# Rework of the first and last slots of the attention pipeline: last group projected in half-group units, last tile's softmax steps moved to the vector engine, warm-up matmuls in the tail

A Trainium2 kernel in raw Bass, reviewed for correctness before it was run.

## The reference

~~~python
import numpy as np
import jax
import jax.numpy as jnp
def _softmax(x, axis=-1):
    return jax.nn.softmax(x, axis=axis)
def _gelu(x):
    return jax.nn.gelu(x, approximate=True)
def _silu(x):
    return jax.nn.silu(x)
def _sigmoid(x):
    return jax.nn.sigmoid(x)
def _layernorm(x, axis=-1, eps=1e-05):
    m = jnp.mean(x, axis=axis, keepdims=True)
    v = jnp.var(x, axis=axis, keepdims=True)
    return (x - m) / jnp.sqrt(v + eps)
def _scatter_add(tgt, idx, src, axis=0):
    return tgt.at[idx].add(src)
def _segment_sum(src, seg, n):
    return jax.ops.segment_sum(src, seg, n)
kernel_name = 'mk_adj_resnorm_d1_adj_r2_c26ffe'
def setup_inputs(seed: int=0):
    np.random.seed(seed)
    _w = jnp.asarray
    def _rec_inputs():
        import jax
        import jax.numpy as jnp
        _gk = jax.random.key(seed)
        x = 7.22e-05 + 1 * jax.random.normal(jax.random.fold_in(_gk, 1), (128, 64, 512), jnp.float32)
        _a = jax.random.bernoulli(jax.random.fold_in(_gk, 2), 0.125, (128, 64, 64))
        _a = jnp.logical_or(_a, jnp.eye(64, dtype=bool))
        adj = _a.astype(jnp.int32)
        return (x, adj)
    x, adj = _rec_inputs()
    def _L0_gnn_setup():
        import jax, jax.numpy as jnp
        import numpy as np
        import math
        D_MODEL = 512
        N_HEADS = 16
        D_HEAD = D_MODEL // N_HEADS
        B, S = (4, 1024)
        key = jax.random.key(seed)
        ks = jax.random.split(key, 10)
        x = jax.random.normal(ks[0], (B, S, D_MODEL), dtype=jnp.float32)
        mask = jax.random.randint(ks[1], (B, S, S), 0, 2, dtype=jnp.int32)
        eye = jnp.eye(S, dtype=jnp.int32)[None]
        mask = jnp.maximum(mask, eye)
        std = 1.0 / math.sqrt(D_MODEL)
        Wq = jax.random.normal(ks[2], (D_MODEL, D_MODEL), dtype=jnp.float32) * std
        Wk = jax.random.normal(ks[3], (D_MODEL, D_MODEL), dtype=jnp.float32) * std
        Wv = jax.random.normal(ks[4], (D_MODEL, D_MODEL), dtype=jnp.float32) * std
        Wo = jax.random.normal(ks[5], (D_MODEL, D_MODEL), dtype=jnp.float32) * std
        bq = jnp.zeros((D_MODEL,), dtype=jnp.float32)
        bk = jnp.zeros((D_MODEL,), dtype=jnp.float32)
        bv = jnp.zeros((D_MODEL,), dtype=jnp.float32)
        bo = jnp.zeros((D_MODEL,), dtype=jnp.float32)
        return {'x': x, 'mask': mask, 'Wq': Wq, 'bq': bq, 'Wk': Wk, 'bk': bk, 'Wv': Wv, 'bv': bv, 'Wo': Wo, 'bo': bo}
    _L0_gnn_all = _L0_gnn_setup()
    _L0_gnn_in = {k: v for k, v in _L0_gnn_all.items() if k in ('Wq', 'bq', 'Wk', 'bk', 'Wv', 'bv', 'Wo', 'bo')}
    del _L0_gnn_all
    return {'x': x, 'adj': adj, 'L0_gnn_Wq': _L0_gnn_in['Wq'], 'L0_gnn_bq': _L0_gnn_in['bq'], 'L0_gnn_Wk': _L0_gnn_in['Wk'], 'L0_gnn_bk': _L0_gnn_in['bk'], 'L0_gnn_Wv': _L0_gnn_in['Wv'], 'L0_gnn_bv': _L0_gnn_in['bv'], 'L0_gnn_Wo': _L0_gnn_in['Wo'], 'L0_gnn_bo': _L0_gnn_in['bo']}
def reference(x, adj, L0_gnn_Wq, L0_gnn_bq, L0_gnn_Wk, L0_gnn_bk, L0_gnn_Wv, L0_gnn_bv, L0_gnn_Wo, L0_gnn_bo):
    import jax
    import jax.numpy as jnp
    def _L0_gnn_ref(x, mask, Wq, bq, Wk, bk, Wv, bv, Wo, bo):
        import jax, jax.numpy as jnp
        import numpy as np
        import math
        D_MODEL = 512
        N_HEADS = 16
        D_HEAD = D_MODEL // N_HEADS
        B, S = (4, 1024)
        b, s, _ = x.shape
        scale = 1.0 / math.sqrt(D_HEAD)
        def heads(t):
            return t.reshape(b, s, N_HEADS, D_HEAD).transpose(0, 2, 1, 3)
        q = heads(x @ Wq + bq)
        k = heads(x @ Wk + bk)
        v = heads(x @ Wv + bv)
        scores = jnp.einsum('bhqd,bhkd->bhqk', q, k) * scale
        scores = jnp.where(mask[:, None] == 0, -jnp.inf, scores)
        attn = jax.nn.softmax(scores, axis=-1)
        out = jnp.einsum('bhqk,bhkd->bhqd', attn, v)
        out = out.transpose(0, 2, 1, 3).reshape(b, s, D_MODEL)
        return out @ Wo + bo
    x = _layernorm(x + _L0_gnn_ref(x, adj, L0_gnn_Wq, L0_gnn_bq, L0_gnn_Wk, L0_gnn_bk, L0_gnn_Wv, L0_gnn_bv, L0_gnn_Wo, L0_gnn_bo), axis=-1)
    return x
_drawn_inputs = setup_inputs
def setup_inputs(seed=0):
    import zlib
    import numpy as np
    out = dict(_drawn_inputs(seed))
    spreads = {'L0_gnn_bq': (0.0, 0.1),
     'L0_gnn_bk': (0.0, 0.1),
     'L0_gnn_bv': (0.0, 0.1),
     'L0_gnn_bo': (0.0, 0.1)}
    factors = {}
    for name, (base, spread) in spreads.items():
        noise = np.random.default_rng([zlib.crc32(name.encode()), seed]).standard_normal(out[name].shape)
        drawn = base * np.exp(spread * noise) if base else spread * noise
        out[name] = jnp.asarray(drawn.astype(out[name].dtype))
    for name, factor in factors.items():
        out[name] = (out[name] * factor).astype(out[name].dtype)
    return out
~~~

## The kernel before

This version passed the check below.

~~~python
from contextlib import ExitStack
import concourse.bass as bass
from concourse import mybir
F32 = mybir.dt.float32
F32R = mybir.dt.float32r
I32 = mybir.dt.int32
ALU = mybir.AluOpType
ACT = mybir.ActivationFunctionType
AX_X = mybir.AxisListType.X
P = 128
GRAPHS, NODES, D = 128, 64, 512
HEADS = 16
DH = D // HEADS
KC = D // P
HC = P // DH
SQ = 32
TILES = GRAPHS * NODES // P
GT = 4
GROUPS = TILES // GT
SCALE = float(DH) ** -0.5
EPS = 1e-5
MASKED = -3.0e38
DMA = 16
LOOP = 2 * GT
START = [("k", 0), ("q", 2), ("k", 1), ("q", 3), ("k", 2), ("k", 3)]
WARM_UP = 9
def wait_for(eng, sem, count):
    if not isinstance(count, int) or count > 0:
        eng.wait_ge(sem, count)
def attention_kernel(nc, xt_dram, x_dram, adj_dram, w_dram, b_dram, out_dram):
    ctx = ExitStack()
    with ctx:
        def sb(name, shape, dt=F32):
            return ctx.enter_context(nc.sbuf_tensor(name, shape, dt))
        def sem(name):
            return ctx.enter_context(nc.semaphore(name))
        w_hi = [sb(f"w{n}_hi", [P, KC, D], F32R) for n in "qkvo"]
        w_lo = [sb(f"w{n}_lo", [P, KC, D], F32R) for n in "qkvo"]
        x_raw = sb("x_raw", [P, 2, KC, D])
        x_hi = sb("x_hi", [P, 2, KC, D], F32R)
        x_lo = sb("x_lo", [P, 2, KC, D], F32R)
        qt = sb("qt", [P, 2, KC, D])
        kt = sb("kt", [P, 2, KC, D])
        v = sb("v", [P, 2, D])
        row = sb("row", [P, 4, D])
        soft = sb("soft", [P, 2, HEADS * NODES])
        pt = sb("pt", [P, HEADS, NODES])
        ot_hi = sb("ot_hi", [P, KC, P], F32R)
        ot_lo = sb("ot_lo", [P, KC, P], F32R)
        adj = sb("adj", [P, 2, GT, NODES], I32)
        bias = sb("bias", [P, 2, GT, NODES])
        bq = sb("bq", [P, KC])
        bk = sb("bk", [P, KC])
        bv = sb("bv", [P, D])
        bo = sb("bo", [P, D])
        top = sb("top", [P, 2, HEADS])
        total = sb("total", [P, 2, HEADS])
        inverse = sb("inverse", [P, 2, HEADS])
        stats = sb("stats", [P, 2, 6])
        moments = sb("moments", [P, 2, 2])
        shifted = sb("shifted", [P, 2, 1])
        rstd = sb("rstd", [P, 2, 1])
        eps = sb("eps", [P, 1])
        minus_half = sb("minus_half", [P, 1])
        psum_s = ctx.enter_context(nc.psum_tensor("psum_s", [P, 4, D], F32))
        psum_o = ctx.enter_context(nc.psum_tensor("psum_o", [P, 2, D], F32))
        psum_v = ctx.enter_context(nc.psum_tensor("psum_v", [P, D], F32))
        psum_k = ctx.enter_context(nc.psum_tensor("psum_k", [P, D], F32))
        psum_y, psum_q = psum_o[:, 0], psum_o[:, 1]
        wq_in = [sem(f"wq_in{n}") for n in range(KC)]
        wk_in = [sem(f"wk_in{n}") for n in range(KC)]
        x0_in = [sem(f"x0_in{n}") for n in range(KC)]
        w_in = {2: sem("wv_in"), 3: sem("wo_in")}
        b_in = sem("b_in")
        x_in = [sem("x_in0"), sem("x_in1")]
        adj_in = [sem("adj_in0"), sem("adj_in1")]
        row_in = [sem(f"row_in{n}") for n in range(4)]
        stored = [sem(f"stored{n}") for n in range(4)]
        w_hi_done = sem("w_hi_done")
        w_lo_done = sem("w_lo_done")
        const_done, warm_done = sem("const_done"), sem("warm_done")
        x_hi_done = sem("x_hi_done")
        x_lo_done = sem("x_lo_done")
        q_proj, k_proj = sem("q_proj"), sem("k_proj")
        q_done, k_done = sem("q_done"), sem("k_done")
        bias_done = sem("bias_done")
        v_proj, v_done = sem("v_proj"), sem("v_done")
        scored = sem("scored")
        masked = sem("masked")
        topped = sem("topped")
        centred = sem("centred")
        exped = sem("exped")
        summed = sem("summed")
        inverted = sem("inverted")
        normed = sem("normed")
        squares_done = sem("squares_done")
        pt_done = sem("pt_done")
        mixed = sem("mixed")
        ot_hi_done = sem("ot_hi_done")
        ot_lo_done = sem("ot_lo_done")
        y_proj = sem("y_proj")
        row_biased = sem("row_biased")
        row_added = sem("row_added")
        row_stats = sem("row_stats")
        row_moments = sem("row_moments")
        row_shifted = sem("row_shifted")
        row_rstd = sem("row_rstd")
        row_done = sem("row_done")
        pe_went_on, dve_went_on, pool_went_on = sem("pe_went_on"), sem("dve_went_on"), sem("pool_went_on")
        w_raw = [qt[:, 1], kt[:, 1], row[:, :, :], soft[:, :, :].rearrange("p a (c n) -> p (a c) n", n=D)]
        def by_head(ap):
            return ap.rearrange("p (h k) -> p h k", k=NODES)
        def run_slots(eng, slot, peeled):
            for c in range(GT):
                slot(0, c)
            with eng.Fori(0, (GROUPS - 1 - peeled) // 2) as i:
                for c in range(GT, GT + LOOP):
                    slot(i, c)
            for c in range(TILES - peeled * GT, TILES + 2):
                slot(0, c)
        block = ctx.enter_context(nc.Block())
        @block.sync
        def _(sp):
            def load_x(i, c):
                g, buf = 2 * i + c // GT, c // GT % 2
                sp.dma_start(x_raw[:, buf], xt_dram[g]).then_inc(x_in[buf], DMA)
            def load_adj(i, c):
                g, buf = 2 * i + c // GT, c // GT % 2
                sp.dma_start(adj[:, buf], adj_dram[g]).then_inc(adj_in[buf], DMA)
            def load_row(i, c):
                if c >= 4:
                    sp.wait_ge(stored[c % 4], DMA * (2 * i + c // 4))
                sp.dma_start(row[:, c % 4], x_dram[8 * i + c]).then_inc(row_in[c % 4], DMA)
            for kc in range(KC):
                sp.dma_start(w_raw[0][:, kc, :], w_dram[0][:, kc, :]).then_inc(wq_in[kc], DMA)
                sp.dma_start(x_raw[:, 0, kc, :], xt_dram[0, :, kc, :]).then_inc(x0_in[kc], DMA)
            for kc in range(KC):
                sp.dma_start(w_raw[1][:, kc, :], w_dram[1][:, kc, :]).then_inc(wk_in[kc], DMA)
            for dst, src in zip((bq, bk, bv, bo), b_dram):
                sp.dma_start(dst[:, :], src).then_inc(b_in, DMA)
            sp.dma_start(w_raw[2], w_dram[2]).then_inc(w_in[2], DMA)
            load_adj(0, 0)
            load_x(0, GT)
            sp.dma_start(w_raw[3], w_dram[3]).then_inc(w_in[3], DMA)
            sp.wait_ge(x_hi_done, KC)
            sp.wait_ge(x_lo_done, KC)
            load_x(0, 2 * GT)
            sp.wait_ge(w_hi_done, 3 * KC)
            sp.wait_ge(w_lo_done, 3 * KC)
            load_row(0, 0)
            def slot(i, c):
                T = 8 * i + c
                if c % GT == 0 and c < TILES - GT:
                    wait_for(sp, bias_done, 2 * i + c // GT)
                    load_adj(i, c + GT)
                if c % GT == 0 and c < TILES - 3 * GT:
                    sp.wait_ge(x_hi_done, T + 2 * GT)
                    sp.wait_ge(x_lo_done, T + 2 * GT)
                    load_x(i, c + 3 * GT)
                if c < TILES - 1:
                    load_row(i, c + 1)
                if c >= 2:
                    sp.wait_ge(row_done, T - 1)
                    sp.dma_start(out_dram[T - 2], row[:, (c - 2) % 4]).then_inc(stored[(c - 2) % 4], DMA)
            run_slots(sp, slot, 3)
            for n in range(4):
                sp.wait_ge(stored[n], DMA * TILES // 4)
        @block.tensor
        def _(pe):
            def split_matmul(out, kc, left_hi, left_lo, right_hi, right_lo):
                nc.tensor.matmul(out, left_hi, right_hi, start=kc == 0, stop=False)
                nc.tensor.matmul(out, left_hi, right_lo, start=False, stop=False)
                return nc.tensor.matmul(out, left_lo, right_hi, start=False, stop=kc == KC - 1)
            def project_v(i, c, kc):
                T, buf, at = 8 * i + c, c // GT % 2, slice(c % GT * P, (c % GT + 1) * P)
                if kc == 0:
                    if c == 0:
                        pe.wait_ge(k_done, KC)
                        pe.wait_ge(w_hi_done, 3 * KC)
                        pe.wait_ge(w_lo_done, 3 * KC)
                    wait_for(pe, v_done, T)
                last = split_matmul(psum_v[:, :], kc, x_hi[:, buf, kc, at], x_lo[:, buf, kc, at],
                                    w_hi[2][:, kc, :], w_lo[2][:, kc, :])
                if kc == KC - 1:
                    last.then_inc(v_proj, 1)
            def project_q_chunk(i, c, kc, bank):
                buf, m = c // GT % 2, slice(c % GT * P, (c % GT + 1) * P)
                return split_matmul(bank, kc, w_hi[0][:, kc, m], w_lo[0][:, kc, m],
                                    x_hi[:, buf, kc, :], x_lo[:, buf, kc, :])
            def project_q(i, c):
                J = 8 * i + c
                if c < 2 * GT:
                    pe.wait_ge(q_done, c)
                if c % GT == 0:
                    pe.wait_ge(x_hi_done, J + GT)
                    pe.wait_ge(x_lo_done, J + GT)
                for kc in range(KC):
                    last = project_q_chunk(i, c, kc, psum_q)
                last.then_inc(q_proj, 1)
            def project_k(i, c, bank=psum_k[:, :]):
                J, buf, m = 8 * i + c, c // GT % 2, slice(c % GT * P, (c % GT + 1) * P)
                wait_for(pe, k_done, J)
                if c % GT == 0 and c > 0:
                    pe.wait_ge(x_hi_done, J + GT)
                    pe.wait_ge(x_lo_done, J + GT)
                for kc in range(KC):
                    if c == 0:
                        pe.wait_ge(w_hi_done, KC + kc + 1)
                        pe.wait_ge(w_lo_done, KC + kc + 1)
                    last = split_matmul(bank, kc, w_hi[1][:, kc, m], w_lo[1][:, kc, m],
                                        x_hi[:, buf, kc, :], x_lo[:, buf, kc, :])
                last.then_inc(k_proj, 1)
            def score(i, c, kc):
                T, buf, t = 8 * i + c, c // GT % 2, c % GT
                if t == 0:
                    pe.wait_ge(q_done, T + kc + 1)
                    pe.wait_ge(k_done, T + kc + 1)
                if kc == 0:
                    wait_for(pe, masked, T)
                for graph in range(2):
                    rows = slice(t * P + graph * NODES, t * P + (graph + 1) * NODES)
                    for r in range(HC):
                        f = slice(r * DH, (r + 1) * DH)
                        last = nc.tensor.matmul(
                            psum_s[graph * NODES:(graph + 1) * NODES, r, kc * NODES:(kc + 1) * NODES],
                            qt[f, buf, kc, rows], kt[f, buf, kc, rows], start=True, stop=True)
                if kc == KC - 1:
                    last.then_inc(scored, 1)
            def mix(i, c):
                T = 8 * i + c
                pe.wait_ge(pt_done, T + 1)
                pe.wait_ge(v_done, T + 1)
                wait_for(pe, row_added, T)
                pe.wait_ge(q_done, min(T + GT + 1, TILES) if isinstance(i, int) else T + GT + 1)
                pe.sem_inc(pe_went_on, 1)
                for kc in range(KC):
                    for r in range(HC):
                        h = kc * HC + r
                        for graph in range(2):
                            keys = slice(graph * NODES, (graph + 1) * NODES)
                            last = nc.tensor.matmul(
                                psum_o[r * DH:(r + 1) * DH, graph, kc * NODES:(kc + 1) * NODES],
                                v[keys, c % 2, h * DH:(h + 1) * DH], pt[keys, r * KC + kc, :],
                                start=True, stop=True)
                last.then_inc(mixed, 1)
            def project_out(i, c):
                T = 8 * i + c
                pe.wait_ge(ot_hi_done, T + 1)
                pe.wait_ge(ot_lo_done, T + 1)
                if c == 0:
                    pe.wait_ge(w_hi_done, 4 * KC)
                    pe.wait_ge(w_lo_done, 4 * KC)
                for kc in range(KC):
                    last = split_matmul(psum_y, kc, ot_hi[:, kc, :], ot_lo[:, kc, :],
                                        w_hi[3][:, kc, :], w_lo[3][:, kc, :])
                last.then_inc(y_proj, 1)
            def slot(i, c):
                if c < TILES:
                    score(i, c, 0)
                    score(i, c, 1)
                    score(i, c, 2)
                    project_v(i, c, 0)
                    project_v(i, c, 1)
                    score(i, c, 3)
                if 2 <= c <= TILES:
                    mix(i, c - 1)
                if c < TILES:
                    project_v(i, c, 2)
                    project_v(i, c, 3)
                if c < TILES - GT:
                    project_k(i, c + GT)
                if c == 1:
                    mix(i, 0)
                if 1 <= c <= TILES:
                    project_out(i, c - 1)
                if c < TILES - GT:
                    project_q(i, c + GT)
            pe.wait_ge(warm_done, 1)
            for _ in range(WARM_UP):
                nc.tensor.matmul(psum_v[:, :], w_hi[3][:, 0, 0:P], w_hi[3][:, 0, :], start=True, stop=True)
            for kc in range(KC):
                pe.wait_ge(w_hi_done, kc + 1)
                pe.wait_ge(w_lo_done, kc + 1)
                pe.wait_ge(x_hi_done, kc + 1)
                pe.wait_ge(x_lo_done, kc + 1)
                first = project_q_chunk(0, 0, kc, psum_q)
                second = project_q_chunk(0, 1, kc, psum_y)
            first.then_inc(q_proj, 1)
            second.then_inc(q_proj, 1)
            for project, c in START:
                if project == "q":
                    project_q(0, c)
                elif c < 3:
                    project_k(0, c)
                else:
                    project_k(0, c, psum_v[:, :])
            run_slots(pe, slot, 1)
        @block.scalar
        def _(act):
            def split_x(i, c):
                buf, t = c // GT % 2, c % GT
                if t == 0:
                    act.wait_ge(x_in[buf], DMA * (i + c // GT // 2 + (1 if buf else 0)))
                    if c >= 2 * GT:
                        act.wait_ge(q_proj, 8 * i + c - GT)
                if c >= 2 * GT:
                    act.wait_ge(v_proj, 8 * i + c - 2 * GT + 1)
                rows = slice(t * P, (t + 1) * P)
                nc.scalar.copy(x_hi[:, buf, :, rows], x_raw[:, buf, :, rows]).then_inc(x_hi_done, 1)
            def read_q(i, c, bank=psum_q):
                J, buf, m = 8 * i + c, c // GT % 2, c % GT
                act.wait_ge(q_proj, J + 1)
                if c >= 2 * GT:
                    act.wait_ge(scored, J - m - GT)
                nc.scalar.activation(qt[:, buf, m, :], bank, ACT.Identity,
                                     bias=bq[:, m:m + 1], scale=1.0).then_inc(q_done, 1)
            def read_k(i, c, bank=psum_k[:, :]):
                J, buf, m = 8 * i + c, c // GT % 2, c % GT
                act.wait_ge(k_proj, J + 1)
                if c >= 2 * GT:
                    act.wait_ge(scored, J - m - GT)
                nc.scalar.activation(kt[:, buf, m, :], bank, ACT.Identity,
                                     bias=bk[:, m:m + 1], scale=1.0).then_inc(k_done, 1)
            def exp(i, c):
                T = 8 * i + c
                act.wait_ge(centred, T + 1)
                nc.scalar.activation(soft[:, c % 2, :], soft[:, c % 2, :], ACT.Exp,
                                     scale=SCALE).then_inc(exped, 1)
            def read_ot(i, c):
                T = 8 * i + c
                act.wait_ge(mixed, T + 1)
                wait_for(act, y_proj, T)
                nc.scalar.copy(ot_hi[:, :, :].rearrange("p c (b q) -> p b c q", b=2),
                               psum_o[:, :, 0:KC * NODES].rearrange("p b (c q) -> p b c q", q=NODES)
                               ).then_inc(ot_hi_done, 1)
            def slot(i, c):
                if 1 <= c <= TILES:
                    read_ot(i, c - 1)
                if c < TILES - 2 * GT:
                    split_x(i, c + 2 * GT)
                if c < TILES:
                    exp(i, c)
                if c < TILES - GT:
                    read_k(i, c + GT)
                    read_q(i, c + GT)
            def split_w(n, kc):
                if n == 0:
                    act.wait_ge(wq_in[kc], DMA)
                elif n == 1:
                    act.wait_ge(wk_in[kc], DMA)
                elif kc == 0:
                    act.wait_ge(w_in[n], DMA)
                nc.scalar.copy(w_hi[n][:, kc, :], w_raw[n][:, kc, :]).then_inc(w_hi_done, 1)
            for kc in range(KC):
                split_w(0, kc)
                act.wait_ge(x0_in[kc], DMA)
                nc.scalar.copy(x_hi[:, 0, kc, :], x_raw[:, 0, kc, :]).then_inc(x_hi_done, 1)
            for kc in range(KC):
                split_w(1, kc)
            act.wait_ge(b_in, DMA * 4)
            read_q(0, 0)
            read_q(0, 1, psum_y)
            for n, (project, c) in enumerate(START):
                if project == "q":
                    read_q(0, c)
                elif c < 3:
                    read_k(0, c)
                else:
                    read_k(0, c, psum_v[:, :])
                for part in (n % 2 * 2, n % 2 * 2 + 1):
                    if n < 2:
                        split_w(2, part)
                    elif n < 4:
                        split_x(0, GT + part)
                    else:
                        split_w(3, part)
            run_slots(act, slot, 3)
        @block.vector
        def _(dve):
            def split_x(i, c):
                buf, rows = c // GT % 2, slice(c % GT * P, (c % GT + 1) * P)
                dve.wait_ge(x_hi_done, 8 * i + c + 1)
                nc.vector.tensor_tensor(x_lo[:, buf, :, rows], x_raw[:, buf, :, rows],
                                        x_hi[:, buf, :, rows].bitcast(F32), ALU.subtract).then_inc(x_lo_done, 1)
            def read_v(i, c):
                T = 8 * i + c
                dve.wait_ge(v_proj, T + 1)
                wait_for(dve, mixed, T - 1)
                nc.vector.tensor_tensor(v[:, c % 2, :], psum_v[:, :], bv[:, :], ALU.add).then_inc(v_done, 1)
            def mask(i, c):
                T = 8 * i + c
                if c % GT == 0:
                    dve.wait_ge(bias_done, 2 * i + c // GT + 1)
                dve.wait_ge(scored, T + 1)
                wait_for(dve, pt_done, T - 1)
                nc.vector.tensor_tensor(
                    soft[:, c % 2, :].rearrange("p (r c k) -> p r c k", r=HC, k=NODES),
                    psum_s[:, :, 0:KC * NODES].rearrange("p r (c k) -> p r c k", k=NODES),
                    bias[:, c // GT % 2, c % GT, :].unsqueeze(1).unsqueeze(1).to_broadcast([P, HC, KC, NODES]),
                    ALU.add).then_inc(masked, 1)
                dve.wait_ge(masked, T + 1)
                nc.vector.tensor_reduce(top[:, c % 2, :], by_head(soft[:, c % 2, :]), AX_X,
                                        ALU.max).then_inc(topped, 1)
            def transpose(i, c):
                T = 8 * i + c
                dve.wait_ge(normed, T + 1)
                wait_for(dve, mixed, T)
                nc.vector.transpose(pt[:, :, :].rearrange("p h q -> p (h q)"),
                                    soft[:, c % 2, :]).then_inc(squares_done, 1)
                dve.wait_ge(squares_done, T + 1)
                for q0 in range(0, P, SQ):
                    half = q0 // SQ % 2
                    k0 = q0 + SQ * (1 - 2 * half)
                    keys = slice((1 - half) * SQ, (2 - half) * SQ)
                    queries = slice(half * SQ, (half + 1) * SQ)
                    last = nc.vector.transpose(pt[k0:k0 + SQ, :, queries],
                                               by_head(soft[q0:q0 + SQ, c % 2, :])[:, :, keys])
                last.then_inc(pt_done, 1)
            def sum_up(i, c):
                T = 8 * i + c
                dve.wait_ge(exped, T + 1)
                nc.vector.tensor_reduce(total[:, c % 2, :], by_head(soft[:, c % 2, :]), AX_X,
                                        ALU.add).then_inc(summed, 1)
                dve.wait_ge(summed, T + 1)
                nc.vector.reciprocal(inverse[:, c % 2, :], total[:, c % 2, :]).then_inc(inverted, 1)
            def split_ot(i, c):
                T = 8 * i + c
                dve.wait_ge(ot_hi_done, T + 1)
                wait_for(dve, y_proj, T)
                nc.vector.tensor_tensor(
                    ot_lo[:, :, :].rearrange("p c (b q) -> p b c q", b=2),
                    psum_o[:, :, 0:KC * NODES].rearrange("p b (c q) -> p b c q", q=NODES),
                    ot_hi[:, :, :].rearrange("p c (b q) -> p b c q", b=2).bitcast(F32),
                    ALU.subtract).then_inc(ot_lo_done, 1)
            def add_row(i, c):
                T = 8 * i + c
                dve.wait_ge(y_proj, T + 1)
                dve.wait_ge(row_biased, T + 1)
                nc.vector.tensor_tensor(row[:, c % 4, :], psum_y, row[:, c % 4, :],
                                        ALU.add).then_inc(row_added, 1)
                dve.wait_ge(row_added, T + 1)
                nc.vector.bn_stats(stats[:, c % 2, :], row[:, c % 4, :]).then_inc(row_stats, 1)
                dve.wait_ge(row_stats, T + 1)
                dve.sem_inc(dve_went_on, 1)
                nc.vector.bn_aggr(moments[:, c % 2, :], stats[:, c % 2, :]).then_inc(row_moments, 1)
            def norm_row(i, c):
                T = 8 * i + c
                dve.wait_ge(row_rstd, T + 1)
                nc.vector.tensor_scalar(row[:, c % 4, :], row[:, c % 4, :], moments[:, c % 2, 0:1],
                                        rstd[:, c % 2, :], ALU.subtract, ALU.mult).then_inc(row_done, 1)
            def slot(i, c):
                if c < TILES:
                    mask(i, c)
                if 1 <= c <= TILES:
                    split_ot(i, c - 1)
                if c < TILES:
                    read_v(i, c)
                if c >= 2:
                    norm_row(i, c - 2)
                if c < TILES - 2 * GT:
                    split_x(i, c + 2 * GT)
                if c < TILES:
                    sum_up(i, c)
                if 1 <= c <= TILES:
                    add_row(i, c - 1)
                if c < TILES:
                    transpose(i, c)
            def split_w(n, kc):
                dve.wait_ge(w_hi_done, n * KC + kc + 1)
                nc.vector.tensor_tensor(w_lo[n][:, kc, :], w_raw[n][:, kc, :],
                                        w_hi[n][:, kc, :].bitcast(F32), ALU.subtract).then_inc(w_lo_done, 1)
            nc.vector.memset(w_hi[3][:, 0, :].bitcast(F32), 0.0).then_inc(warm_done, 1)
            for kc in range(KC):
                split_w(0, kc)
                dve.wait_ge(x_hi_done, kc + 1)
                nc.vector.tensor_tensor(x_lo[:, 0, kc, :], x_raw[:, 0, kc, :],
                                        x_hi[:, 0, kc, :].bitcast(F32), ALU.subtract).then_inc(x_lo_done, 1)
            for n in (1, 2):
                for kc in range(KC):
                    split_w(n, kc)
            dve.wait_ge(b_in, DMA * 4)
            for c in range(GT, 2 * GT):
                split_x(0, c)
            for kc in range(KC):
                split_w(3, kc)
            dve.wait_ge(w_lo_done, 4 * KC)
            run_slots(dve, slot, 3)
        @block.gpsimd
        def _(pool):
            def make_bias(i, c):
                g, buf = 2 * i + c // GT, c // GT % 2
                pool.wait_ge(adj_in[buf], DMA * (i + c // GT // 2 + 1))
                if c >= 2 * GT:
                    pool.wait_ge(masked, 4 * g - GT)
                pool.sem_inc(pool_went_on, 1)
                nc.gpsimd.tensor_scalar(bias[:, buf], adj[:, buf], 0.0, MASKED, ALU.is_equal,
                                        ALU.mult).then_inc(bias_done, 1)
            def add_bo(i, c):
                T = 8 * i + c
                pool.wait_ge(row_in[c % 4], DMA * (2 * i + c // 4 + 1))
                nc.gpsimd.tensor_tensor(row[:, c % 4, :], row[:, c % 4, :], bo[:, :],
                                        ALU.add).then_inc(row_biased, 1)
            def centre(i, c):
                T = 8 * i + c
                pool.wait_ge(topped, T + 1)
                nc.gpsimd.tensor_tensor(by_head(soft[:, c % 2, :]), by_head(soft[:, c % 2, :]),
                                        top[:, c % 2, :].unsqueeze(2).to_broadcast([P, HEADS, NODES]),
                                        ALU.subtract).then_inc(centred, 1)
            def norm(i, c):
                T = 8 * i + c
                pool.wait_ge(inverted, T + 1)
                nc.gpsimd.tensor_tensor(by_head(soft[:, c % 2, :]), by_head(soft[:, c % 2, :]),
                                        inverse[:, c % 2, :].unsqueeze(2).to_broadcast([P, HEADS, NODES]),
                                        ALU.mult).then_inc(normed, 1)
            def make_rstd(i, c):
                T = 8 * i + c
                pool.wait_ge(row_moments, T + 1)
                nc.gpsimd.tensor_tensor(shifted[:, c % 2, :], moments[:, c % 2, 1:2], eps[:, :],
                                        ALU.add).then_inc(row_shifted, 1)
                pool.wait_ge(row_shifted, T + 1)
                nc.gpsimd.tensor_tensor(rstd[:, c % 2, :], shifted[:, c % 2, :], minus_half[:, :],
                                        ALU.pow).then_inc(row_rstd, 1)
            def slot(i, c):
                if c < TILES:
                    centre(i, c)
                if c % GT == 1 and c < TILES - GT:
                    make_bias(i, c + GT)
                if c < TILES:
                    norm(i, c)
                if 1 <= c <= TILES:
                    make_rstd(i, c - 1)
                if c < TILES:
                    add_bo(i, c)
            nc.gpsimd.memset(eps[:, :], EPS)
            nc.gpsimd.memset(minus_half[:, :], -0.5).then_inc(const_done, 1)
            pool.wait_ge(const_done, 1)
            make_bias(0, 0)
            pool.wait_ge(b_in, DMA * 4)
            run_slots(pool, slot, 1)
_SHAPES = {"xt": (GROUPS, P, KC, D), "x": (TILES, P, D), "adj": (GROUPS, P, GT, NODES)}
def kernel(x, adj, L0_gnn_Wq, L0_gnn_bq, L0_gnn_Wk, L0_gnn_bk, L0_gnn_Wv, L0_gnn_bv, L0_gnn_Wo, L0_gnn_bo):
    import numpy as np
    import concourse.bacc as bacc
    from concourse.bass_utils import run_bass_kernel_spmd
    x, adj = np.asarray(x), np.asarray(adj)
    rows = x.reshape(TILES, P, D)
    arrays = {
        "xt": np.ascontiguousarray(x.reshape(GROUPS, GT * P, KC, P).transpose(0, 3, 2, 1)),
        "x": np.ascontiguousarray(rows),
        "adj": np.ascontiguousarray(adj.reshape(GROUPS, GT, P, NODES).transpose(0, 2, 1, 3)),
    }
    for name, w in zip("qkvo", (L0_gnn_Wq, L0_gnn_Wk, L0_gnn_Wv, L0_gnn_Wo)):
        arrays["w" + name] = np.ascontiguousarray(np.asarray(w).reshape(KC, P, D).transpose(1, 0, 2))
    for name, b in zip("qkvo", (L0_gnn_bq, L0_gnn_bk, L0_gnn_bv, L0_gnn_bo)):
        b = np.asarray(b)
        arrays["b" + name] = np.ascontiguousarray(b.reshape(KC, P).T if name in "qk" else b.reshape(1, D))
    arrays = {f"in_{n}": a for n, a in arrays.items()}
    nc = bacc.Bacc("TRN2", target_bir_lowering=False, num_devices=1)
    dram = {n: nc.dram_tensor(n, a.shape, mybir.dt.from_np(a.dtype), kind="ExternalInput").ap()
            for n, a in arrays.items()}
    out = nc.dram_tensor("out_rows", (TILES, P, D), F32, kind="ExternalOutput").ap()
    by_feature = [dram[f"in_b{n}"] for n in "qk"]
    on_all_rows = [dram[f"in_b{n}"].to_broadcast([P, D]) for n in "vo"]
    attention_kernel(nc, dram["in_xt"], dram["in_x"], dram["in_adj"], [dram[f"in_w{n}"] for n in "qkvo"],
                     by_feature + on_all_rows, out)
    result = run_bass_kernel_spmd(nc, [arrays], core_ids=[0])
    return result.results[0]["out_rows"].reshape(GRAPHS, NODES, D)
~~~

## The change

The change shortens the head and tail of the 64-tile pipeline. The last group's Q and K projections are cut into eight half-group units that share the `psum_k` bank and fill slots 56 to 61, so the tensor engine has work near the end. The last tile's `centre` and `norm` move from GpSimd to the vector engine, and the last four transposes go ahead of `add_row`. Extra dummy matmuls keep the PE clock up during the last waits, and some waits that other waits already cover are dropped.

~~~diff
--- before.py
+++ after.py
@@ -22,9 +22,11 @@
 MASKED = -3.0e38
 DMA = 16
 LOOP = 2 * GT
 START = [("k", 0), ("q", 2), ("k", 1), ("q", 3), ("k", 2), ("k", 3)]
-WARM_UP = 9
+LAST = TILES - GT
+UNITS = {LAST - 4: (0, 1), LAST - 3: (2,), LAST - 2: (3,), LAST - 1: (4, 5), LAST: (6,), LAST + 1: (7,)}
+WARM_START, WARM_PT, WARM_OT = 9, 18, 5
 def wait_for(eng, sem, count):
     if not isinstance(count, int) or count > 0:
         eng.wait_ge(sem, count)
 def attention_kernel(nc, xt_dram, x_dram, adj_dram, w_dram, b_dram, out_dram):
@@ -117,8 +119,18 @@
                 for c in range(GT, GT + LOOP):
                     slot(i, c)
             for c in range(TILES - peeled * GT, TILES + 2):
                 slot(0, c)
+        def centre(eng, ops, i, c):
+            eng.wait_ge(topped, 8 * i + c + 1)
+            ops.tensor_tensor(by_head(soft[:, c % 2, :]), by_head(soft[:, c % 2, :]),
+                              top[:, c % 2, :].unsqueeze(2).to_broadcast([P, HEADS, NODES]),
+                              ALU.subtract).then_inc(centred, 1)
+        def norm(eng, ops, i, c):
+            eng.wait_ge(inverted, 8 * i + c + 1)
+            ops.tensor_tensor(by_head(soft[:, c % 2, :]), by_head(soft[:, c % 2, :]),
+                              inverse[:, c % 2, :].unsqueeze(2).to_broadcast([P, HEADS, NODES]),
+                              ALU.mult).then_inc(normed, 1)
         block = ctx.enter_context(nc.Block())
         @block.sync
         def _(sp):
             def load_x(i, c):
@@ -187,20 +199,17 @@
                 buf, m = c // GT % 2, slice(c % GT * P, (c % GT + 1) * P)
                 return split_matmul(bank, kc, w_hi[0][:, kc, m], w_lo[0][:, kc, m],
                                     x_hi[:, buf, kc, :], x_lo[:, buf, kc, :])
             def project_q(i, c):
-                J = 8 * i + c
                 if c < 2 * GT:
                     pe.wait_ge(q_done, c)
-                if c % GT == 0:
-                    pe.wait_ge(x_hi_done, J + GT)
-                    pe.wait_ge(x_lo_done, J + GT)
                 for kc in range(KC):
                     last = project_q_chunk(i, c, kc, psum_q)
                 last.then_inc(q_proj, 1)
             def project_k(i, c, bank=psum_k[:, :]):
                 J, buf, m = 8 * i + c, c // GT % 2, slice(c % GT * P, (c % GT + 1) * P)
-                wait_for(pe, k_done, J)
+                if c != 3:
+                    wait_for(pe, k_done, J)
                 if c % GT == 0 and c > 0:
                     pe.wait_ge(x_hi_done, J + GT)
                     pe.wait_ge(x_lo_done, J + GT)
                 for kc in range(KC):
@@ -209,13 +218,28 @@
                         pe.wait_ge(w_lo_done, KC + kc + 1)
                     last = split_matmul(bank, kc, w_hi[1][:, kc, m], w_lo[1][:, kc, m],
                                         x_hi[:, buf, kc, :], x_lo[:, buf, kc, :])
                 last.then_inc(k_proj, 1)
+            def project_unit(n):
+                buf, half, w, proj = LAST // GT % 2, n // 4 * 2 * P, 1 - n % 2, (k_proj, q_proj)[n % 2]
+                if n == 0:
+                    pe.wait_ge(x_hi_done, TILES)
+                    pe.wait_ge(x_lo_done, TILES)
+                pe.wait_ge((q_done, k_done)[n % 2], LAST + (n + 1) // 2)
+                for m in (n // 2 % 2 * 2, n // 2 % 2 * 2 + 1):
+                    for kc in range(KC):
+                        last = split_matmul(psum_k[:, m % 2 * 2 * P:(m % 2 + 1) * 2 * P], kc,
+                                            w_hi[w][:, kc, m * P:(m + 1) * P], w_lo[w][:, kc, m * P:(m + 1) * P],
+                                            x_hi[:, buf, kc, half:half + 2 * P], x_lo[:, buf, kc, half:half + 2 * P])
+                last.then_inc(proj, 1)
             def score(i, c, kc):
                 T, buf, t = 8 * i + c, c // GT % 2, c % GT
-                if t == 0:
+                if t == 0 and c < LAST:
                     pe.wait_ge(q_done, T + kc + 1)
                     pe.wait_ge(k_done, T + kc + 1)
+                elif t % 2 == 0 and c >= LAST:
+                    pe.wait_ge(q_done, LAST + t + kc // 2 + 1)
+                    pe.wait_ge(k_done, LAST + t + kc // 2 + 1)
                 if kc == 0:
                     wait_for(pe, masked, T)
                 for graph in range(2):
                     rows = slice(t * P + graph * NODES, t * P + (graph + 1) * NODES)
@@ -230,9 +254,12 @@
                 T = 8 * i + c
                 pe.wait_ge(pt_done, T + 1)
                 pe.wait_ge(v_done, T + 1)
                 wait_for(pe, row_added, T)
-                pe.wait_ge(q_done, min(T + GT + 1, TILES) if isinstance(i, int) else T + GT + 1)
+                if c == 0:
+                    pe.wait_ge(q_done, GT + 2)
+                elif c < LAST - GT:
+                    pe.wait_ge(q_done, T + GT + 1)
                 pe.sem_inc(pe_went_on, 1)
                 for kc in range(KC):
                     for r in range(HC):
                         h = kc * HC + r
@@ -261,24 +288,37 @@
                     score(i, c, 2)
                     project_v(i, c, 0)
                     project_v(i, c, 1)
                     score(i, c, 3)
-                if 2 <= c <= TILES:
+                if c == 1:
+                    project_q(0, 1 + GT)
+                elif 2 <= c <= TILES:
+                    if c == TILES:
+                        pe.wait_ge(v_done, TILES)
+                        keep_warm(WARM_PT)
                     mix(i, c - 1)
                 if c < TILES:
                     project_v(i, c, 2)
                     project_v(i, c, 3)
-                if c < TILES - GT:
+                if c == 1:
+                    mix(0, 0)
+                if c < LAST - GT:
                     project_k(i, c + GT)
-                if c == 1:
-                    mix(i, 0)
+                elif c in UNITS:
+                    project_unit(UNITS[c][0])
+                elif c == TILES:
+                    keep_warm(WARM_OT)
                 if 1 <= c <= TILES:
                     project_out(i, c - 1)
-                if c < TILES - GT:
+                if c < LAST - GT and c != 1:
                     project_q(i, c + GT)
+                elif c in UNITS and len(UNITS[c]) > 1:
+                    project_unit(UNITS[c][1])
+            def keep_warm(count):
+                for _ in range(count):
+                    nc.tensor.matmul(psum_v[:, :], w_hi[3][:, 0, 0:P], w_hi[3][:, 0, :], start=True, stop=True)
             pe.wait_ge(warm_done, 1)
-            for _ in range(WARM_UP):
-                nc.tensor.matmul(psum_v[:, :], w_hi[3][:, 0, 0:P], w_hi[3][:, 0, :], start=True, stop=True)
+            keep_warm(WARM_START)
             for kc in range(KC):
                 pe.wait_ge(w_hi_done, kc + 1)
                 pe.wait_ge(w_lo_done, kc + 1)
                 pe.wait_ge(x_hi_done, kc + 1)
@@ -293,9 +333,9 @@
                 elif c < 3:
                     project_k(0, c)
                 else:
                     project_k(0, c, psum_v[:, :])
-            run_slots(pe, slot, 1)
+            run_slots(pe, slot, 3)
         @block.scalar
         def _(act):
             def split_x(i, c):
                 buf, t = c // GT % 2, c % GT
@@ -320,8 +360,18 @@
                 if c >= 2 * GT:
                     act.wait_ge(scored, J - m - GT)
                 nc.scalar.activation(kt[:, buf, m, :], bank, ACT.Identity,
                                      bias=bk[:, m:m + 1], scale=1.0).then_inc(k_done, 1)
+            def read_unit(n):
+                buf, half = LAST // GT % 2, n // 4 * 2 * P
+                to, b, proj, done = ((kt, bk, k_proj, k_done), (qt, bq, q_proj, q_done))[n % 2]
+                act.wait_ge(proj, LAST + n // 2 + 1)
+                act.wait_ge(scored, LAST - GT)
+                for m in (n // 2 % 2 * 2, n // 2 % 2 * 2 + 1):
+                    last = nc.scalar.activation(
+                        to[:, buf, m, half:half + 2 * P], psum_k[:, m % 2 * 2 * P:(m % 2 + 1) * 2 * P],
+                        ACT.Identity, bias=b[:, m:m + 1], scale=1.0)
+                last.then_inc(done, 1)
             def exp(i, c):
                 T = 8 * i + c
                 act.wait_ge(centred, T + 1)
                 nc.scalar.activation(soft[:, c % 2, :], soft[:, c % 2, :], ACT.Exp,
@@ -333,17 +383,23 @@
                 nc.scalar.copy(ot_hi[:, :, :].rearrange("p c (b q) -> p b c q", b=2),
                                psum_o[:, :, 0:KC * NODES].rearrange("p b (c q) -> p b c q", q=NODES)
                                ).then_inc(ot_hi_done, 1)
             def slot(i, c):
+                if c == 1:
+                    read_q(0, 1 + GT)
                 if 1 <= c <= TILES:
                     read_ot(i, c - 1)
                 if c < TILES - 2 * GT:
                     split_x(i, c + 2 * GT)
                 if c < TILES:
                     exp(i, c)
-                if c < TILES - GT:
+                if c < LAST - GT:
                     read_k(i, c + GT)
-                    read_q(i, c + GT)
+                    if c != 1:
+                        read_q(i, c + GT)
+                elif c in UNITS:
+                    for n in UNITS[c]:
+                        read_unit(n)
             def split_w(n, kc):
                 if n == 0:
                     act.wait_ge(wq_in[kc], DMA)
                 elif n == 1:
@@ -450,8 +506,10 @@
                                         rstd[:, c % 2, :], ALU.subtract, ALU.mult).then_inc(row_done, 1)
             def slot(i, c):
                 if c < TILES:
                     mask(i, c)
+                if c == TILES - 1:
+                    centre(dve, nc.vector, i, c)
                 if 1 <= c <= TILES:
                     split_ot(i, c - 1)
                 if c < TILES:
                     read_v(i, c)
@@ -460,11 +518,15 @@
                 if c < TILES - 2 * GT:
                     split_x(i, c + 2 * GT)
                 if c < TILES:
                     sum_up(i, c)
+                if c == TILES - 1:
+                    norm(dve, nc.vector, i, c)
+                if LAST <= c < TILES:
+                    transpose(i, c)
                 if 1 <= c <= TILES:
                     add_row(i, c - 1)
-                if c < TILES:
+                if c < LAST:
                     transpose(i, c)
             def split_w(n, kc):
                 dve.wait_ge(w_hi_done, n * KC + kc + 1)
                 nc.vector.tensor_tensor(w_lo[n][:, kc, :], w_raw[n][:, kc, :],
@@ -499,20 +561,8 @@
                 T = 8 * i + c
                 pool.wait_ge(row_in[c % 4], DMA * (2 * i + c // 4 + 1))
                 nc.gpsimd.tensor_tensor(row[:, c % 4, :], row[:, c % 4, :], bo[:, :],
                                         ALU.add).then_inc(row_biased, 1)
-            def centre(i, c):
-                T = 8 * i + c
-                pool.wait_ge(topped, T + 1)
-                nc.gpsimd.tensor_tensor(by_head(soft[:, c % 2, :]), by_head(soft[:, c % 2, :]),
-                                        top[:, c % 2, :].unsqueeze(2).to_broadcast([P, HEADS, NODES]),
-                                        ALU.subtract).then_inc(centred, 1)
-            def norm(i, c):
-                T = 8 * i + c
-                pool.wait_ge(inverted, T + 1)
-                nc.gpsimd.tensor_tensor(by_head(soft[:, c % 2, :]), by_head(soft[:, c % 2, :]),
-                                        inverse[:, c % 2, :].unsqueeze(2).to_broadcast([P, HEADS, NODES]),
-                                        ALU.mult).then_inc(normed, 1)
             def make_rstd(i, c):
                 T = 8 * i + c
                 pool.wait_ge(row_moments, T + 1)
                 nc.gpsimd.tensor_tensor(shifted[:, c % 2, :], moments[:, c % 2, 1:2], eps[:, :],
@@ -520,14 +570,14 @@
                 pool.wait_ge(row_shifted, T + 1)
                 nc.gpsimd.tensor_tensor(rstd[:, c % 2, :], shifted[:, c % 2, :], minus_half[:, :],
                                         ALU.pow).then_inc(row_rstd, 1)
             def slot(i, c):
-                if c < TILES:
-                    centre(i, c)
+                if c < TILES - 1:
+                    centre(pool, nc.gpsimd, i, c)
                 if c % GT == 1 and c < TILES - GT:
                     make_bias(i, c + GT)
-                if c < TILES:
-                    norm(i, c)
+                if c < TILES - 1:
+                    norm(pool, nc.gpsimd, i, c)
                 if 1 <= c <= TILES:
                     make_rstd(i, c - 1)
                 if c < TILES:
                     add_bo(i, c)
~~~

## The check

The check is the build for the chip, then a run in the instruction-level simulator with its race detector on. The run must end, and the outputs must be finite and agree with the reference within bounds. The ways it can end:

A. it passes
B. a data race: two accesses to the same memory (SBUF, PSUM or DRAM) that nothing orders, a PSUM bank conflict among them
C. a semaphore race: a wait that different increments can meet, or an increment or clear that is not ordered with a wait and can change what the wait sees
D. deadlock or hang: instructions wait on each other for ever, whether the build finds the cycle, the simulator stops, or the run times out
E. NaN or inf turns up in an output or on the way
F. wrong values: finite, but they differ from the reference by more than the check allows
G. a read of memory that was never written or still holds another tile's data, or an access out of bounds
H. the build refuses the kernel: no space, an operand or instruction that the hardware rules do not allow, or a check of the builder such as low-precision accumulation
I. the chip stops the program with an error

## The review, before the run

The constants are TILES = 64, GT = 4, LAST = 60. Every `run_slots(..., 3)` runs slots 0–3, six trips covering slots 4–51, then slots 52–65 unrolled with i = 0. Inside the loop c is 4..11, so no `c in UNITS`, `c == 1` or `c >= LAST` branch can fire there. GpSimd keeps `peeled` = 1, and its new test `c < TILES - 1` differs only at unrolled slot 63.

**Place of least trust: two engines increment `centred` and `normed`.**
- GpSimd gives increments 1–63 and DVE gives the 64th.
- ACT's `exp(62)` waits `centred` ≥ 63. DVE's `sum_up(62)` waits `exped` ≥ 63 before DVE reaches slot 63. The DVE increment therefore follows both GpSimd's last increment and ACT's wait.
- For `normed`, DVE's own `transpose(62)` waits 63 before `norm(63)` runs. No wait can be met by the wrong increment.

**Units in `psum_k`.**
- Unit n waits `(q_done, k_done)[n % 2]` at `LAST + (n + 1) // 2`: 60, 61, 61, 62, 62, 63, 63, 64. Each value is the read of the previous unit.
- Unit 0 uses `q_done` ≥ 60. ACT issues `read_k(59)` before `read_q(59)`, so the bank is free. Relying on in-order completion has precedent in the four transposes that share one `pt_done`.
- The two m groups occupy columns 0:256 and 256:512 and run one after the other. The second `start` clears written-bits, not data, as the Trainium skill's PSUM page states. `score` already depends on this.
- ACT waits `proj` ≥ `LAST + n // 2 + 1`, giving 61 to 64 for K and Q alike.

**Units into `qt`/`kt`.**
- Group 15 uses buffer 1. The old reader is group 13, covered by `scored` ≥ 56.
- Score waits are 61 and 62 for tile 60, and 63 and 64 for tile 62. They match units 0–3 (tokens 0:256) and 4–7 (256:512). Later ACT writes touch columns that tiles 60 and 61 do not read.
- `x_hi_done` and `x_lo_done` reach 4 + 60 = 64, which is what unit 0 waits for. That also covers `project_v(60)` and later.

**`psum_q` shared with `mix`.**
- Its last Q use is `project_q(59)` in slot 55. `mix(55)` waits `q_done` ≥ 60, and later mixes need no Q wait.
- In slot 1, `project_q(0, 5)` waits `q_done` ≥ 5. ACT reads it first in its slot 1, and `mix(0,0)` waits 6. `project_q` for J = 6 and 7 still waits in order.

**Dropped waits.**
- `project_k` for the same or an earlier chunk waits for x before every `project_q` from J = 4 on. For J = 5, `project_k(0,4)` in slot 0 waited 8.
- `project_k(0,3)` without the `k_done` wait writes `psum_v`, which only earlier PE warm-ups touched. `project_v(0)` still waits `k_done` ≥ 4.

**Hang search.**
- Slot 1: PE `project_q(5)`, ACT `read_q(5)`, PE `mix(0)`, ACT `read_ot(0)`, DVE `split_ot(0)`. No step needs a later one.
- Slots 56–61: each second unit waits on ACT after `exp(c)`, which needs only `score(c)`, DVE `mask(c)` and GpSimd `centre(c)`.
- Slots 60–63: `transpose(c)` needs `normed` ≥ c + 1 and `mixed` ≥ c, both independent of `add_row(c-1)`. GpSimd runs `norm(c)` before `make_rstd(c-1)`.
- Slot 63: GpSimd goes straight to `make_rstd(62)`, which DVE's `add_row(62)` feeds.

**DVE softmax of tile 63.** `centre` waits `topped` 64, `sum_up` waits `exped` 64, `norm` waits `inverted` 64 and `transpose` waits `normed` 64. Every in-place step on `soft[:, 1]` is ordered, and `mask(63)` waits `pt_done` ≥ 62.

**GpSimd with fewer waits.** `rstd[:, 0]` for tile 62 is written after `row_moments` ≥ 63, which follows `norm_row(60)` in DVE order.

**Warm-up.** `keep_warm` in slot 64 follows `v_done` ≥ 64. Nothing reads `psum_v` afterwards, and `w_hi[3]` is final.

**Shapes, build and numerics.** Outputs are [128, 256] within one bank, the operands are rounded F32R tiles, and the bias slice `b[:, m:m + 1]` matches m. The arithmetic is unchanged.

Chances: A 89, B 4, C 3, D 2, E 0, F 1, G 0, H 1, I 0.

Forecast: A

## The result

The version passed the check.

## An earlier try

An earlier version of this change failed with a data race:

~~~text
PsumBankConflict: PSUM bank conflict (core 0): Activation READ(psum_o) and the earlier DVE READ(psum_o) both use PSUM bank 5, partitions 0-31, and nothing orders them: the earlier instruction is DVE instruction #39 and engine Activation is only synchronized with DVE instructions through #38. Two engines may not access one 2048-byte PSUM bank within the same 32-partition quadrant at the same time, reads included and whether or not their bytes overlap (here partitions 0-127 on DVE and 0-127 on Activation): the bank is one single-ported RAM per partition and the hardware does not arbitrate. On trn2 the NEFF runs to completion and NRT reports TRAINIUM_NC_ERROR_TYPE_PSUM_COLLISION (NRT_EXEC_COMPLETED_WITH_ERR, code 1004), a colliding read can return corrupted data and a colliding Activation or DVE write is mostly dropped; measured for every pairing of a PE write, an Activation read or write and a DVE read or write in one block, clean across quadrants and across banks. Order the two with a semaphore wait, or put them on different banks. (neuron-cc's scheduler fences such pairs, in a pass concourse does not run; Tile serializes the accesses to each PSUM bank.)
[cut]
~~~

From that version to this one:

~~~diff
--- before.py
+++ after.py
@@ -255,7 +255,9 @@
                 pe.wait_ge(pt_done, T + 1)
                 pe.wait_ge(v_done, T + 1)
                 wait_for(pe, row_added, T)
-                if c < LAST - GT:
+                if c == 0:
+                    pe.wait_ge(q_done, GT + 2)
+                elif c < LAST - GT:
                     pe.wait_ge(q_done, T + GT + 1)
                 pe.sem_inc(pe_went_on, 1)
                 for kc in range(KC):
@@ -382,18 +384,18 @@
                                psum_o[:, :, 0:KC * NODES].rearrange("p b (c q) -> p b c q", q=NODES)
                                ).then_inc(ot_hi_done, 1)
             def slot(i, c):
+                if c == 1:
+                    read_q(0, 1 + GT)
                 if 1 <= c <= TILES:
                     read_ot(i, c - 1)
                 if c < TILES - 2 * GT:
                     split_x(i, c + 2 * GT)
                 if c < TILES:
                     exp(i, c)
-                if c == 1:
-                    read_q(0, 1 + GT)
-                    read_k(0, 1 + GT)
-                elif c < LAST - GT:
+                if c < LAST - GT:
                     read_k(i, c + GT)
-                    read_q(i, c + GT)
+                    if c != 1:
+                        read_q(i, c + GT)
                 elif c in UNITS:
                     for n in UNITS[c]:
                         read_unit(n)
~~~

## Why

The riskiest place is slot 1, and the earlier try decides it. `psum_q` is `psum_o[:, 1]`, so Q projections, `mix`, `read_ot` and `split_ot` all use that bank. In the kernel before, from slot 1 on, `project_q` followed `project_out`, which waits `ot_lo_done`. A later `read_q` therefore also came after `split_ot`. Moving `project_q(0, 1 + GT)` ahead of `mix(0, 0)` removes that order.

In the earlier try ACT ran `read_ot(0)`, `split_x`, `exp(1)` and only then `read_q(0, 5)`. Counting DVE data instructions from 1, without waits, 25 belong to the start-up and 11 to slot 0. `mask(1)` is then #37 and #38, and `split_ot(0)` is #39, the first DVE read of `psum_o`. Instruction #38 raises `topped`, GpSimd's `centre(1)` waits for that, and `exp(1)` waits for `centred`. This is the message's "only synchronized with DVE instructions through #38". The ACT read of `psum_o` that follows `exp(1)` in slot 1 is `read_q(0, 5)`.

The same try held a second fault, not run to its end. `mix(0, 0)` waited `q_done` ≥ 5, which `read_q(0, 4)` already meets. ACT's `read_ot(0)` waits for `mixed`, so `mix` would have overwritten columns 0:256 of Q chunk 5 before `read_q(0, 5)` read them.

The fix has two halves:
- `read_q(0, 1 + GT)` now stands before `read_ot(0)` on ACT.
- `pe.wait_ge(q_done, GT + 2)` makes `mix(0, 0)` wait for that read. `split_ot(0)` follows `ot_hi_done`, which follows `mixed`, so DVE is ordered too.

Either half alone fails by the code (not run). With only the move, PE may write the bank while ACT reads it. With only the wait, ACT reaches `read_ot(0)` before `read_q(0, 5)` and PE reaches `mix(0, 0)`. ACT then waits for `mixed` from PE, and PE waits for `q_done` from ACT, for ever.

**Units in `psum_k`.** Each unit waits for the read of the one before: `(q_done, k_done)[n % 2]` at 60, 61, 61, 62, 62, 63, 63, 64. For unit 0, `score(56, 3)` earlier in slot 56 has already waited `q_done` ≥ 60 and `k_done` ≥ 60, so `read_k(59)` is covered directly. For units 1 to 7, a target one lower would let unit n overwrite columns that ACT has not read (not run).

**Units into scores.** Units 0–3 fill tokens 0:256 and units 4–7 fill 256:512. `LAST + t + kc // 2 + 1` gives 61 and 62 for tile 60, and 63 and 64 for tile 62. The old contents of buffer 1 belong to group 13, covered by `act.wait_ge(scored, LAST - GT)`, which is 56.

**Two engines on one semaphore.** GpSimd raises `centred` and `normed` 63 times each, and DVE adds the 64th. DVE reaches `centre` for tile 63 only after `sum_up(62)` waited `exped` ≥ 63. It reaches `norm` for tile 63 only after `transpose(62)` waited `normed` ≥ 63. Neither 63rd wait can be met by the DVE increment.

**Tail.** `pe.wait_ge(v_done, TILES)` puts the dummy matmuls after the last read of `psum_v`. For slots 60–63, `transpose(c)` needs `mixed` ≥ c and `normed` ≥ c + 1, neither of which needs `add_row(c - 1)`.

The runs do not test each unit wait or each dropped wait singly, and they give no timing, so neither the shorter tail nor the warm clock is shown.

## On a chip

The units signal on their second activation alone (`last.then_inc(done, 1)`), so a chip run would still have to confirm that completions on one engine keep order; the code shows the reliance, and the Trainium skill's PSUM page gives only strict FIFO queues for ScalarE. Whether the dummy matmuls hold the PE clock up is also left open, since nothing shown measures it.

## The review in hindsight

The forecast was right. The deciding step for the area that had failed earlier was "ACT reads it first in its slot 1, and `mix(0,0)` waits 6". Those are the two changes that separate this version from the failed try. The value lists for the units and the argument for the 64th increments of `centred` and `normed` also hold against the code. For unit 0 the review's issue-order argument is not needed, since `score(56, 3)` waits `k_done` ≥ 60 earlier in the same slot.

There is one real gap. The section on `psum_q` lists PE and ACT only, while the tool's report was about DVE's `split_ot(0)` reading the same bank. The review mentions `split_ot(0)` only in its search for hangs. It does not say that the moved `project_q(0, 5)` loses the order that `project_out`'s `ot_lo_done` wait gave. The chain `q_done` 6, `mix(0, 0)`, `mixed`, `read_ot(0)`, `ot_hi_done`, `split_ot(0)` closes that pair and could have been written out.

`psum_q` also ranked below the shared semaphores as the place of least trust, although a bank shared by three engines was the riskier one.

## What to carry to other kernels

When a producer is moved earlier on one engine, list every reader and writer of its PSUM bank on every engine, and check which of them were ordered only through the old position. Read against read counts too: the tool's report was an ACT read and a DVE read of one bank. When a wait is raised to cover a moved read, check that the engine doing the read reaches it before anything that depends on the waiter.
